# A change to a kernel

A Trainium2 kernel in Tile. Each change is traced through the code before it is run; then its result is given, and at the end why.

## The inputs

From the reference program:

~~~python
kernel_name = 'mk_adaln_attn_ffn_d2_seqx_r4_ca2e54'
~~~

The reference program's inputs, by name, type and shape:

~~~text
x: float32 [16, 256, 256]
fside_BxSxS_0: float32 [16, 256, 256]
itok_B_0_5: int32 [16]
itok_B_0_63: int32 [16]
condB_zX: float32 [16]
condB_zY: float32 [16]
condB_zR: float32 [16]
itok_B_0_15: int32 [16]
L0_cond_braak_embed: float32 [6, 256]
L0_attn_w_qkv: float32 [768, 256]
L0_attn_b_qkv: float32 [768]
L0_attn_w_out: float32 [256, 256]
L0_attn_b_out: float32 [256]
L0_cond2_W: float32 [64, 256, 256]
L0_cond2_b: float32 [64, 256]
L0_ffn_w_gate: float32 [704, 256]
L0_ffn_w_up: float32 [704, 256]
L0_ffn_w_down: float32 [256, 704]
L1_attn_g_norm: float32 [256]
L1_attn_W_qkv: float32 [256, 3072]
L1_attn_W_out: float32 [1024, 256]
L1_attn_pm: float32 [2, 16, 16, 64]
L1_cond2_fc1_w: float32 [1024, 256]
L1_cond2_fc1_b: float32 [1024]
L1_cond2_fc2_w: float32 [192, 1024]
L1_cond2_fc2_b: float32 [192]
L1_cond2_experts_w: float32 [16, 64, 1024]
L1_cond2_experts_b: float32 [16, 64]
L1_ffn_w_router: float32 [8, 256]
L1_ffn_W1: float32 [8, 1024, 256]
L1_ffn_b1: float32 [8, 1024]
L1_ffn_W2: float32 [8, 256, 1024]
L1_ffn_b2: float32 [8, 256]
L1_ffn_Ws1: float32 [1024, 256]
L1_ffn_bs1: float32 [1024]
L1_ffn_Ws2: float32 [256, 1024]
L1_ffn_bs2: float32 [256]
~~~

## The kernel

This version passes the check below. Parts that the changes do not touch are left out, as marked.

~~~python
import math
from contextlib import ExitStack
import numpy as np
import concourse.bacc as bacc
import concourse.bass as bass
import concourse.tile as tile
from concourse import mybir
from concourse.bass_utils import run_bass_kernel_spmd
from concourse.masks import make_causal_mask, make_identity
F32 = mybir.dt.float32
I32 = mybir.dt.int32
BF16 = mybir.dt.bfloat16
AF = mybir.ActivationFunctionType
ALU = mybir.AluOpType
AX = mybir.AxisListType
P = 128
S = 256
D = 256
H = 16
DH0 = 16
DH1 = 64
PM = 16
FF0 = 704
FF1 = 1024
NE = 8
TOPK = 2
BLOCK = 16
NEG = -1e30
EPS = float(np.finfo(np.float32).eps)
OUT_SCALE = 1.0 / math.sqrt(1 + TOPK / NE)
TT = 256
SPARE = NE // 2
REGION = 16
MAGIC = 1.5 * 2.0**22
class Ctx:
    pass
def mm(nc, out, pairs, start=True, stop=True):
    last = len(pairs) - 1
    for i, (lhsT, rhs) in enumerate(pairs):
        nc.tensor.matmul(out, lhsT, rhs, start=start and i == 0, stop=stop and i == last)
def bank(k):
    return k.ps.tile([P, 512], F32, name=f"bank{k.stream}", tag=f"bank{k.stream}")
def copies(k):
    k.turn = not k.turn
    return k.nc.scalar.copy if k.turn else k.nc.vector.tensor_copy
def setup(ctx, tc, a, n_batch):
    nc = tc.nc
    k = Ctx()
    k.nc, k.tc, k.a, k.B, k.turn, k.stream = nc, tc, a, n_batch, False, 0
    k.const = ctx.enter_context(tc.tile_pool(name="const", bufs=1))
    c = k.const
    k.ident = c.tile([P, P], F32, name="ident")
    make_identity(nc, k.ident)
    k.mask = c.tile([P, 2 * P], F32, name="mask")
    nc.gpsimd.memset(k.mask[:, :P], 0.0)
    make_causal_mask(nc, k.mask[:, P:], mask_val=NEG)
    k.idx = c.tile([64, 3, n_batch], I32, name="idx")
    k.onehot = c.tile([16, n_batch], F32, name="onehot")
    k.n_tiles = (TOPK * n_batch * S + NE * (TT - 1)) // TT
    dram = ctx.enter_context(tc.tile_pool(name="dram", bufs=1, space=bass.MemoryType.DRAM))
    k.ysort = dram.tile([NE * REGION * TT, D], F32, name="ysort")
    k.osort = dram.tile([k.n_tiles * TT, D], F32, name="osort")
    k.zero = c.tile([P, D], F32, name="zero")
    nc.gpsimd.memset(k.zero, 0.0)
    k.yd = [dram.tile([P, 2 * S], F32, name=f"yd{b}") for b in range(n_batch)]
    k.xd = [dram.tile([S, D], F32, name=f"xd{b}") for b in range(n_batch)]
    return k
def transposed(k, dst, blocks):
    nc = k.nc
    for i in range(0, len(blocks), 4):
        group = blocks[i : i + 4]
        w = [math.prod(x.shape[1:]) for x in group]
        pt = bank(k).rearrange("p (i t) -> p i t", t=P)
        for j, x in enumerate(group):
            nc.tensor.transpose(pt[: w[j], j, :], x, k.ident)
        j = 0
        while j < len(group):
            e = j
            while e < len(group) and w[e] == w[j]:
                e += 1
            copies(k)(dst[: w[j], i + j : i + e, :], pt[: w[j], j:e, :])
            j = e
class Op:
    def __init__(self, choices, outs, ins):
        self.choices, self.outs, self.ins = choices, outs, ins
        self.filler = False
COSTS = {"DVE": (0.15, 0.00105), "ACT": (0.16, 0.00083), "POOL": (0.30, 0.0016)}
HOP = 0.055
LANDING, MOVED = 3.2, 1.5
DRAIN, TAIL = 0.17, 0.25
SIDE = 0.125
TURN = 0.02
GAP = 0.6
AHEAD = 3
SWITCH = 2.6
EASE = 1.0
ORDER = {
    "PE": "f a m x e g y d b v s p k u gate up down fill",
    "DVE": "f a m x d e s v b y g p gate u up k down fill",
    "ACT": "f a m x e p v y b d g s k gate up u down fill",
    "POOL": "a f m x y e v d s g p up k u gate down b fill",
    "SP": "f a m x e v y d s g p k u gate up down b fill",
}
BANK_LATER = {"PE": None, "DVE": True, "ACT": False, "POOL": None, "SP": None}
def is_ap(x):
    return hasattr(x, "tensor") and hasattr(x, "shape")
def row_size(ap):
    return math.prod(ap.shape[1:])
def rows_of(op):
    if len(op.ins) < 2 or op.ins[0].shape[0] > 64:
        return None
    first, n = op.ins[0].start_partition() // 32, 1 + (op.ins[0].shape[0] > 32)
    return range(first, first + n), 0.15 + 0.02 * (n > 1) + row_size(op.ins[1]) * (0.0019 if n > 1 else 0.00165)
class Want:
    def __init__(self, free, ins):
        self.free, self.ins = free, ins
def in_psum(ap):
    return ap.tensor.name.startswith(("pair", "single"))
def on_chip(ap):
    return getattr(ap.tensor, "tag", None) is not None
class Unit:
    def __init__(self, name, engine):
        self.name, self.engine = name, engine
    def __getattr__(self, fn):
        call = getattr(self.engine, fn)
        def make(*args, **kw):
            aps = [x for x in args if is_ap(x)] + [v for n, v in kw.items() if is_ap(v) and n not in ("out", "accum_out")]
            outs = [kw[n] for n in ("out", "accum_out") if n in kw and is_ap(kw[n])]
            if "out" not in kw:
                outs.insert(0, aps.pop(0))
            cost = self.cost(fn, outs, aps) + SWITCH * (AF.Gelu in args)
            return Op([(self.name, cost, lambda: call(*args, **kw))], outs, aps)
        return make
    def cost(self, fn, outs, ins):
        if self.name == "SP":
            return 0.5
        if self.name == "PE":
            if fn == "transpose":
                return 0.109
            lhsT, rhs = ins
            rows, cols, t = lhsT.shape[0], row_size(lhsT), row_size(rhs) / 593
            if rows <= 64:
                return SIDE
            return max(t / 3.7, 0.1) if cols <= 32 else max(t / 1.5, 0.15) if cols <= 64 else t
        fixed, each = COSTS[self.name]
        n = max(row_size(x) for x in outs[:1] + ins)
        if fn == "reciprocal":
            each = 0.006
        if fn == "affine_select":
            fixed, each = 0.2, 0.00095
        if self.name == "ACT" and len(ins) > 1 and len(outs) == 1:
            fixed += 0.1
        if self.name == "DVE" and len(ins) > 1 and not any(in_psum(x) for x in outs + ins):
            each *= 1.4
        return fixed + each * n + (0.3 if len(outs) > 1 else 0)
def weave(streams):
    free, written, read, rings = {}, {}, {}, {}
    quarters = [0.0] * 4
    turn, narrow = None, False
    names = lambda aps: [x.tensor.name for x in aps]
    def ready(op, engine):
        t = 0.0
        for n in names(op.ins):
            when, by = written.get(n, (0.0, engine))
            t = max(t, when + (HOP if by != engine else 0.0))
        for x in op.outs:
            n = x.tensor.name
            before = [written.get(n), read.get(n)]
            ring = rings.get(getattr(x.tensor, "tag", None), [])
            if n not in ring and ring:
                bufs = x.tensor.bufs or x.tensor.tag_meta.bufs
                if len(ring) >= bufs:
                    before += [written.get(ring[-bufs]), read.get(ring[-bufs])]
            for p in before:
                if p and not (p[1] == engine and engine in ("SP", "PE")):
                    t = max(t, p[0] + (HOP if p[1] != engine else 0.0))
        return t
    def issue(op, choice, start):
        engine, cost, call = choice
        free[engine] = start + cost
        end = start + cost
        if engine == "SP":
            end += MOVED if on_chip(op.ins[0]) else LANDING
        if engine == "PE":
            part = rows_of(op)
            if part:
# ... lines 187 to 201 left out
    def least(want):
        return min(want.free, key=lambda x: ready(Op([], [x], []), "PE"))
    waiting = [[s, None, None] for s in streams]
    ranks = {e: {f"stage_{n}": i for i, n in enumerate(names.split())} for e, names in ORDER.items()}
    while waiting:
        best, moved, found = None, False, []
        for w in waiting:
# ... lines 209 to 217 left out
            if isinstance(w[1], Want):
                if not w[1].free:
                    continue
                op = Op([("PE", 0.0, None)], [least(w[1])], w[1].ins)
            else:
                op = w[1]
            for c in op.choices:
                start = max(ready(op, c[0]), free.get(c[0], 0.0))
                part = None
                if c[0] == "PE" and c[2]:
                    part = rows_of(op)
                    start = max(start, max(quarters[q] for q in part[0]) if part else max(quarters) - TAIL * narrow)
                    if w is not turn and not (part and narrow):
                        start += TURN
                late = GAP if op.filler else 0.0
                if c[0] == "DVE" and len(op.choices) > 1:
                    late += EASE
                late += 0.01 * (any(in_psum(x) for x in op.ins) == BANK_LATER[c[0]])
# ... lines 236 to 239 left out
        waiting = [w for w in waiting if w[0] is not None]
        if best is not None:
# ... lines 242 to 245 left out
            else:
                issue(w[1], c, start)
                if c[0] == "PE" and not w[1].filler:
                    turn, narrow = w, rows_of(w[1]) is not None
            w[1] = None
        else:
            assert moved, "all streams wait"
PAIRS = 2
class Stages:
    pass
def mm_(g, out, pairs, start=True, stop=True):
    last = len(pairs) - 1
    for i, (lhsT, rhs) in enumerate(pairs):
        yield g.pe.matmul(out, lhsT, rhs, start=start and i == 0, stop=stop and i == last)
def copy_(g, dst, src):
    a, v = g.act.copy(dst, src), g.dve.tensor_copy(dst, src)
    return Op(a.choices + v.choices, a.outs, a.ins)
def shifted_(g, dst, src, by):
    a, v = g.act.activation(dst, src, AF.Identity, bias=by), g.dve.tensor_scalar(dst, src, by, None, ALU.add)
    return Op(a.choices + v.choices, a.outs, a.ins)
def scaled_(g, t, by):
    a, v = g.act.activation(t, t, AF.Copy, scale=by), g.dve.tensor_scalar(t, t, by, None, ALU.mult)
    return Op(a.choices + v.choices, a.outs, a.ins)
def woven(k):
    nc, tc = k.nc, k.tc
    with ExitStack() as ctx:
        g = Stages()
        g.k, g.a, g.B, g.ident = k, k.a, k.B, k.ident
        g.pe, g.dve, g.act = Unit("PE", nc.tensor), Unit("DVE", nc.vector), Unit("ACT", nc.scalar)
        g.pool, g.sp = Unit("POOL", nc.gpsimd), Unit("SP", nc.sync)
        pool = lambda name, bufs, **kw: ctx.enter_context(tc.tile_pool(name=name, bufs=bufs, **kw))
# ... lines 277 to 279 left out
        g.attention0 = tc.tile_pool(name="sa", bufs=1, side="right")
        g.a_ = g.attention0.__enter__()
        space = bass.MemoryType.PSUM
        psum = pool("psum", 1, space=space)
        g.pairs = [psum.tile([P, 2, 512], F32, name=f"pair{i}") for i in range(PAIRS)]
        g.singles = [psum.tile([P, 512], F32, name=f"single{i}") for i in range(8 - 2 * PAIRS)]
        g.zT = {}
        g.v1, g.live, g.kT, g.qk, g.v = {}, {}, {}, {}, {}
# ... lines 288 to 290 left out
        with tc.manual_schedule():
            weave([globals()[f"stage_{n}"](g) for n in ORDER["PE"].split()])
def stage_fill(g):
    one = g.singles.pop()
    while g.done["A"] < 1:
        op = g.pe.matmul(one[:, :P], g.ident, g.ident, start=True, stop=True)
        op.filler = True
        yield op
    g.singles.append(one)
def load(g, pool, name, shape, src):
    t = pool.tile(shape, F32, name=name)
    return t, g.sp.dma_start(out=t, in_=src)
def row_of(g, src, which, b):
    i = g.k.nc.sync.value_load(g.k.idx[0:1, which, b : b + 1], min_val=0, max_val=src.shape[0] - 1)
    return src[bass.ds(i, 1)].to_broadcast([P, D])
def tile_a(g, n, name, bufs=1, tag=None):
    return g.a_.tile([P, n], F32, name=name, tag=tag or name, bufs=bufs)
def single(g, *ins):
    return (yield Want(g.singles, ins))
def pair(g, *ins):
    return (yield Want(g.pairs, ins))
def quad(g, *ins):
    yield lambda: not g.taking
    g.taking = True
    two = [(yield from pair(g, *ins)), (yield from pair(g, *ins))]
    g.taking = False
    return two
# ... lines 318 to 343 left out
def head_constants(g):
    small = lambda name, *shape: g.w.tile([P, *shape], F32, name=name)
    g.turn = []
    for name in ("cos0", "sin0", "nsin0"):
        t, w = getattr(g, name), small(f"{name}_qk", 2, 2, DH0 // 2)
        yield g.pool.tensor_scalar(w[:, :, 0, :], t, DH0**-0.5, None, ALU.mult)
        yield g.pool.tensor_copy(w[:, :, 1, :], t)
        g.turn.append(w)
    g.halves = small("halves", 2)
    yield g.dve.tensor_reduce(g.halves, g.ident.rearrange("p (g r d) -> p r g d", g=4, r=2), AX.XY, ALU.add)
def stage_m(g):
    for i in range(2 * g.B):
        yield lambda: g.done["J"] > i // 2 and g.done["T"] >= 2 * i - 1
        yield from heads_scores(g, i)
        g.done["M"] = i + 1
def stage_x(g):
    for i in range(2 * g.B):
        prob = {}
        for st in (1, 0):
            for jp in range(2):
                key = i, st, jp
                yield lambda: key in g.shifted
                prob[st, jp] = yield from heads_exponential(g, st, *g.shifted.pop(key))
        g.kT[i] = prob
        g.done["X"] = i + 1
def stage_e(g):
    for b in range(g.B):
        oT = g.a_.tile([P, 2, S], F32, name="b_oT", tag="b_oT")
# ... lines 372 to 377 left out
        for st in range(2):
# ... lines 379 to 385 left out
def fetch_c(g):
    k, a = g.k, g.a
    k.h0 = k.tc.tile_pool(name="moe_h0", bufs=1, side="right")
    w = k.h0.__enter__()
    k.early = {"hT0": w.tile([P, 8, 512], F32, name="hT0")}
    def get(name, shape, src):
        k.early[name] = t = w.tile(shape, F32, name=name)
        yield g.sp.dma_start(out=t, in_=src)
# ... lines 394 to 397 left out
    k.early["wr"] = wr = w.tile([P, 2, P + NE], F32, name="wr")
    yield g.sp.dma_start(out=wr[:, :, P:], in_=a["w_router"])
    g.done["C"] = 1
def stage_b(g):
# ... lines 402 to 412 left out
    bias2 = g.w.tile([P, g.B], F32, name="bias2")
# ... lines 414 to 419 left out
    held, ahead = [], iter(pieces)
    def fetch():
        b, j = next(ahead, (None, None))
        if b is None:
            return
        t = tile_l(g, [P, 2, P], "bw", AHEAD)
        f = slice(2 * (j % 4), 2 * (j % 4) + 2)
        if j < 8:
# ... lines 428 to 439 left out
    for b in range(g.B):
        yield lambda: g.done["L"] > b
        x = g.x.pop(b)
        xT = tile_l(g, [P, 2, S], "bx")
        one = yield from single(g, x)
        pt = one.rearrange("p (c s t) -> p c s t", c=2, s=2)
# ... lines 446 to 450 left out
        g.done["B"] = b + 1
        hT = tile_l(g, [P, 8, S], "bh")
        for f in range(8):
            yield from fetch()
# ... lines 455 to 474 left out
def hidden(k, blk):
    return k.early["hT0"] if blk % 2 == 0 else k.hp.tile([P, 8, 512], F32, name="hT", tag="hT")
def untwined(t):
    return t.rearrange("p c (t r) -> p c r t", r=2)
def twined(t):
    return t.rearrange("p c (r t) -> p c r t", r=2)
def fetch_a(g, b):
    a = g.a
    g.x[b] = g.xp.tile([P, 2, D], F32, name="x", tag="x")
    xT = g.a_.tile([P, 2, S], F32, name="xT", tag="xT")
    fT = g.a_.tile([P, 2, S], F32, name="fT", tag="fT")
    f = g.a_.tile([P, 2, D], F32, name="f", tag="f")
    e = g.a_.tile([P, D], F32, name="emb", tag="emb")
# ... lines 488 to 497 left out
def cross_attention(g, b):
    xT, fT, f, emb = g.io.pop(b)
    wide = lambda name: g.a_.tile([P, 2, S], F32, name=name, tag="aw", bufs=3)
    qT = wide("a_qT")
    yield g.pool.tensor_tensor(qT, xT, emb.unsqueeze(1).to_broadcast([P, 2, S]), ALU.add)
    e = wide("a_e")
    stat = tile_a(g, 4, "a_stat", 2)
    two = yield from pair(g, qT, fT)
    sc = two[:, :, :S]
    for st in range(2):
        yield from mm_(g, sc[:, st, :], [(qT[:, c, st * P : (st + 1) * P], fT[:, c, :]) for c in range(2)])
    yield g.dve.tensor_reduce(stat[:, 0:2], sc, AX.X, ALU.max, negate=True)
    for st in range(2):
        one = lambda i: stat[:, i + st : i + st + 1]
        yield g.act.activation(e[:, st, :], sc[:, st, :], AF.Exp, bias=one(0), accum_out=one(2))
    g.pairs.append(two)
    yield g.dve.reciprocal(stat[:, 2:4], stat[:, 2:4])
    for st in range(2):
        yield scaled_(g, e[:, st, :], stat[:, 2 + st : 3 + st])
    eT = wide("a_eT")
    one = yield from single(g, e)
    pt = one.rearrange("p (c s) -> p c s", c=2)
    for c in range(2):
        for st in range(2):
            yield g.pe.transpose(pt[:, c, st * P : (st + 1) * P], e[:, st, c * P : (c + 1) * P], g.ident)
    yield copy_(g, eT, pt)
    g.singles.append(one)
    one = yield from single(g, eT)
    po = one.rearrange("p (c s) -> p c s", c=2)
    for dc in range(2):
        yield from mm_(g, po[:, dc, :], [(f[:, c, dc * P : (dc + 1) * P], eT[:, c, :]) for c in range(2)])
    hT = wide("a_hT")
    yield copy_(g, hT, po)
    g.singles.append(one)
    return hT
def project_heads(g, b, hT):
    out = g.qk[b] = g.a_.tile([P, 2, 2 * D], F32, name="b_qk", tag="b_qk")
    v = g.v[b] = g.a_.tile([P, 2, D], F32, name="b_v", tag="b_v", bufs=2)
    for st in range(2):
        tok = slice(st * P, (st + 1) * P)
        pq = yield from pair(g, hT)
        yield from mm_(g, pq[:, 0, :], [(hT[:, c, tok], g.wqkv[:, c, 0 : 2 * D]) for c in range(2)])
        yield from mm_(g, pq[:, 1, :D], [(hT[:, c, tok], g.wqkv[:, c, 2 * D : 3 * D]) for c in range(2)])
        qk = tile_a(g, 2 * D, "b_raw")
        yield g.dve.tensor_tensor(qk, pq[:, 0, :], g.bqkv[:, 0 : 2 * D], ALU.add)
        yield g.dve.tensor_tensor(v[:, st, :], pq[:, 1, :D], g.bqkv[:, 2 * D : 3 * D], ALU.add)
        g.pairs.append(pq)
        wide = [P, 2, H, DH0 // 2]
        pairs = lambda t, r: t.rearrange("p (w n i r) -> p w n i r", w=2, i=DH0 // 2, r=2)[:, :, :, :, r]
        table = lambda t: t[:, st].unsqueeze(2).to_broadcast(wide)
        cos, sin, nsin = g.turn
        t1, t2 = (tile_a(g, 2 * D, name, 3, "aw") for name in ("b_t1", "b_t2"))
        for r in range(2):
            yield g.dve.tensor_tensor(pairs(t1, r), pairs(qk, r), table(cos), ALU.mult)
            yield g.dve.tensor_tensor(pairs(t2, r), pairs(qk, 1 - r), table(sin if r else nsin), ALU.mult)
        yield g.pool.tensor_tensor(out[:, st, :], t1, t2, ALU.add)
def row32(j, n):
    return slice(32 * j, 32 * j + n)
def heads_scores(g, i):
    b, c = divmod(i, 2)
    qk = g.qk[b]
    t = g.a_.tile([P, 2, S], F32, name="b_qkT", tag="b_qkT")
    one = yield from single(g, qk)
    pt = one.rearrange("p (i s) -> p i s", i=2)
    for which in range(2):
        for st in range(2):
            src = qk[:, st, which * D + c * P : which * D + (c + 1) * P]
            yield g.pe.transpose(pt[:, which, st * P : (st + 1) * P], src, g.ident)
    yield copy_(g, t, pt)
    g.singles.append(one)
    kd = g.a_.tile([P, 2, S], F32, name="b_diag", tag="b_diag")
    wide = [P, 2, S]
    yield g.pool.tensor_tensor(
        kd, t[:, 1, :].unsqueeze(1).to_broadcast(wide), g.halves.unsqueeze(2).to_broadcast(wide), ALU.mult
    )
    mask = g.k.mask[:, P:].unsqueeze(1).unsqueeze(1).to_broadcast([P, 2, 2, P])
    for st in (1, 0):
        n = (st + 1) * P
        four = yield from quad(g, t, kd)
        for j in range(4):
            rows = row32(j, 32)
            lhsT, rhs = t[rows, 0, st * P : (st + 1) * P], kd[rows, :, :n]
            yield g.pe.matmul(four[j // 2][:, j % 2, : 2 * n], lhsT, rhs, start=True, stop=True)
        stat = g.a_.tile([P, 3, 8], F32, name="b_stat", tag="b_stat", bufs=4)
        made = []
        for jp, two in enumerate(four):
            e = g.a_.tile([P, 4, n], F32, name=f"b_e{st}", tag=f"b_e{st}", bufs=2 + st)
            raw = two[:, :, : 2 * n].rearrange("p j (r k) -> p j r k", r=2)
            sc = e.rearrange("p (j r) k -> p j r k", r=2)
            yield g.dve.tensor_tensor(sc[:, :, :, n - P :], raw[:, :, :, n - P :], mask, ALU.add)
            if st:
                yield copy_(g, sc[:, :, :, :P], raw[:, :, :, :P])
            g.pairs.append(two)
            made.append(e)
        for jp, e in enumerate(made):
            own = stat[:, :, 4 * jp : 4 * jp + 4]
            yield g.dve.tensor_reduce(own[:, 0], e, AX.X, ALU.max, negate=True)
            g.shifted[i, st, jp] = e, own
def heads_exponential(g, st, e, own):
    n = (st + 1) * P
    for h in range(4):
        one = lambda w: own[:, w, h : h + 1]
        yield g.act.activation(e[:, h, :], e[:, h, :], AF.Exp, bias=one(0), accum_out=one(1))
    yield g.dve.reciprocal(own[:, 2], own[:, 1])
    yield g.pool.tensor_tensor(e, e, own[:, 2].unsqueeze(2).to_broadcast([P, 4, n]), ALU.mult)
    return e
def heads_values(g, b, c, prob, oT):
    v, turned = g.v[b], []
    for jp in range(2):
        t = g.a_.tile([P, 4, 3, P], F32, name="b_pT", tag="b_pT", bufs=2)
        e = prob[0, jp]
        one = yield from single(g, e)
        pt = one.rearrange("p (h q) -> p h q", h=4)
        for h in range(4):
            yield g.pe.transpose(pt[:, h, :], e[:, h, :], g.ident)
        yield copy_(g, t[:, :, 0, :], pt)
        g.singles.append(one)
        e = prob[1, jp]
        for h0 in (0, 2):
            one = yield from single(g, e)
            pt = one.rearrange("p (h k q) -> p h k q", h=2, k=2)
            for h in range(2):
                for kb in range(2):
                    yield g.pe.transpose(pt[:, h, kb, :], e[:, h0 + h, kb * P : (kb + 1) * P], g.ident)
            yield copy_(g, t[:, h0 : h0 + 2, 1:, :], pt)
            g.singles.append(one)
        g.done["T"] += 1
        turned.append(t.rearrange("p h k q -> p h (k q)"))
    po = yield from single(g, *turned, v)
    by_half = po.rearrange("p (r s) -> p r s", r=2)
    for kb in range(2):
        for j in range(4):
            lhsT = v[:, kb, c * P + 32 * j : c * P + 32 * (j + 1)]
            pT = turned[j // 2][:, 2 * (j % 2) : 2 * (j % 2) + 2, :]
            rhs = pT[:, :, S:] if kb else pT[:, :, :S]
            yield g.pe.matmul(by_half[row32(j, 32), :, kb * P :], lhsT, rhs, start=kb == 0, stop=kb == 1)
    which, own = lambda r: g.halves[:, r : r + 1], twined(oT[:, c : c + 1, :])
    first, other = untwined(by_half[:, 0:1, :]), untwined(by_half[:, 1:2, :])
    a = g.act.activation(own, first, AF.Copy, scale=which(0))
    d = g.dve.tensor_scalar(own, first, which(0), None, ALU.mult)
    yield Op(a.choices + d.choices, a.outs, a.ins)
    yield g.dve.scalar_tensor_tensor(own, other, which(1), own, ALU.mult, ALU.add)
    g.singles.append(po)
def stage_f(g):
    k, a = g.k, g.a
    regions = NE * REGION * TT // (2 * g.B)
    for b in range(g.B):
        yield lambda b=b: g.done["Y"] > b
        yield from feed_forward0(g, b)
        for i in (2 * b, 2 * b + 1):
            rows = k.ysort[i * regions : (i + 1) * regions, :].rearrange("(p r) d -> p r d", p=P)
            yield g.sp.dma_start(out=rows, in_=k.zero.unsqueeze(1).to_broadcast([P, regions // P, D]))
        g.done["F"] = b + 1
def stage_y(g):
    g.wc, g.yT = {}, {}
    yield lambda: hasattr(g, "wout0")
    yield from fetch_f(g, 0)
    yield lambda: g.done["W"] == 3
    for b in range(g.B):
        yield lambda b=b: g.done["A"] > b
        g.yT[b] = yield from conditioned_rows(g, b)
        if b + 1 < g.B:
            yield from fetch_f(g, b + 1)
        g.done["Y"] = b + 1
def fetch_f(g, b):
    wc = g.f_.tile([P, 2, D], F32, name="wc", tag="wc")
    bc = g.f_.tile([P, D], F32, name="bc", tag="bc")
    which = g.k.nc.sync.value_load(g.k.idx[0:1, 1, b : b + 1], min_val=0, max_val=63)
    yield g.sp.dma_start(out=wc, in_=g.a["cat_w"][bass.ds(which, 1)].rearrange("e p c h -> p (e c) h"))
    yield g.sp.dma_start(out=bc, in_=row_of(g, g.a["L0_cond2_b"], 1, b))
    g.wc[b] = wc, bc
def quantize(g, src, dst, n, rows=P, scratch=None):
# ... lines 670 to 672 left out
    scratch = scratch or (lambda tag, width: g.f_.tile([P, width], F32, name=tag, tag=tag))
# ... lines 674 to 702 left out
def scratch_l(g, wide, narrow):
    tags = dict(q_xn=wide[0], q_big=wide[1])
    shape = {"f_pT": [P, 4, P], "f_prob": [P, 2, 4, PM + P], "f_v": [P, 2, 4 * DH1]}
    bufs = {"f_pT": 3, "f_prob": 2, "f_v": 3}
    def tile_(tag, width):
        if tag not in tags:
            return tile_l(g, [P, width], f"{tag}_{narrow}")
        home = tags[tag]
        t = tile_l(g, shape[home], home, bufs[home])
        dims = " ".join("abc"[: len(shape[home]) - 1])
        return t.rearrange(f"p {dims} -> p ({dims})")
    return tile_
# ... lines 715 to 737 left out
def stage_gate(g):
    g.gateT = g.w.tile([P, 2, FF0], F32, name="gateT")
    raw = lambda: g.f_.tile([P, 2, D], F32, name="raw", tag="wide", bufs=3)
    yield from quant_rows(g, "L0_ffn_w_gate", g.gateT, raw, None)
    g.done["W"] += 1
def stage_up(g):
    g.upT = g.w.tile([P, 2, FF0], F32, name="upT")
    scratch = scratch_l(g, ("f_pT", "f_pT"), "up")
    yield from quant_rows(g, "L0_ffn_w_up", g.upT, lambda: tile_l(g, [P, 2, D], "f_v", 3), scratch)
    g.done["W"] += 1
def stage_down(g):
    g.downT = g.w.tile([P, 6, D], F32, name="downT")
    scratch = scratch_l(g, ("f_prob", "f_prob"), "down")
    for r in range(2):
        raw = g.f_.tile([P, FF0], F32, name="raw", tag="d_h")
        yield g.sp.dma_start(out=raw, in_=g.a["L0_ffn_w_down"][r * P : (r + 1) * P, :])
        g.done["R"] += r == 0
        yield from quantize(g, raw, raw, FF0, P, scratch)
        blocks = [raw[:, i : min(i + P, FF0)] for i in range(0, FF0, P)]
        yield from transposed_f(g, g.downT[:, :, r * P : (r + 1) * P], blocks)
    g.done["W"] += 1
def conditioned_rows(g, b):
    x, (wc, bc) = g.x[b], g.wc.pop(b)
    wide = lambda name: g.f_.tile([P, 2, S], F32, name=name, tag="wide", bufs=3)
# ... lines 762 to 767 left out
    py = one.rearrange("p (s d) -> p s d", s=2)
    for st in range(2):
# ... lines 770 to 777 left out
    def scratch(tag, width):
        if tag in spare:
            return spare[tag].rearrange("p c s -> p (c s)")
        return g.f_.tile([P, 2 * D // BLOCK], F32, name=f"{tag}_y", tag=f"{tag}_y")
# ... lines 782 to 784 left out
def feed_forward0(g, b):
# ... lines 786 to 788 left out
    for st in range(2):
        h = g.f_.tile([P, FF0], F32, name="d_h", tag="d_h")
        for i in range(2):
# ... lines 792 to 795 left out
            th = g.f_.tile([P, half], F32, name="d_th", tag="d_th")
# ... lines 797 to 806 left out
        hT = g.f_.tile([P, 6, P], F32, name="d_hT", tag="d_hT")
# ... lines 808 to 814 left out
def tile_l(g, shape, name, bufs=1, tag=None):
    return g.l_.tile(shape, F32, name=name, tag=tag or name, bufs=bufs)
def stage_p(g):
    k, a = g.k, g.a
    yield lambda: g.done["A"] > 0 and g.done["W"] == 3
    g.lap, one = g.w.tile([P, 2, P], F32, name="lap"), g.ident
# ... lines 821 to 831 left out
    idxf = g.w.tile([16, g.B], F32, name="idxf")
    yield g.dve.tensor_copy(idxf, k.idx[0:16, 2, :])
    yield g.dve.tensor_scalar(k.onehot, idxf, g.iota, None, ALU.is_equal)
    zc = g.w.tile([P, g.B], F32, name="zc")
# ... lines 836 to 845 left out
    g.pmo = g.w.tile([P, 2, D], F32, name="pmo")
    spare = lambda n: tile_l(g, [P, 2, 4, PM + P], "f_prob", 2).rearrange("p s j w -> p (s j w)")[:, : 4 * n]
    pmv = spare(S).rearrange("p (c w) -> p c w", c=2)
    yield g.sp.dma_start(out=pmv, in_=a["pmv"])
    turned = []
    for c in range(2):
        pmvT = tile_l(g, [P, 4, P], "f_pT", 3)
        one = yield from single(g, pmv)
        pt = one.rearrange("p (i t) -> p i t", i=4)
# ... lines 855 to 859 left out
    for c, pmvT in enumerate(turned):
        wo = spare(D).rearrange("p (i w) -> p i w", i=4)
        yield g.sp.dma_start(out=wo, in_=a["w_out1"][:, 4 * c : 4 * c + 4, :])
        one = yield from single(g, pmvT, wo)
        pm = one[:, :D]
        yield from mm_(g, pm, [(pmvT[:, i, :], wo[:, i, :]) for i in range(4)])
        yield copy_(g, g.pmo[:, c, :], pm)
        g.singles.append(one)
    g.keys = [g.w.tile([P, 2, 2, PM + P], F32, name=f"keys{n}") for n in range(4)]
    part = tile_l(g, [P, 2, S], "f_t1q").rearrange("p r s -> p (r s)")[:, : 8 * PM]
    part = part.rearrange("p (n a m) -> p n a m", n=4, a=2)
    for h in range(4):
        for r in range(2):
            src = a["pmk"][row32(h, 32), :, r, h * PM : (h + 1) * PM]
            dst = part[64 * (h % 2) + r : 64 * (h % 2) + 64 : 2, :, h // 2, :]
            yield g.sp.dma_start(out=dst, in_=src)
    for n in range(4):
        yield g.pool.tensor_copy(g.keys[n][:, :, :, 0:PM], part[:, n].unsqueeze(2).to_broadcast([P, 2, 2, PM]))
    g.mhalf = g.w.tile([P, 2], F32, name="mhalf")
    yield g.pool.memset(g.mhalf, -0.5)
# ... lines 880 to 882 left out
    for i in range(4 * g.B):
        yield lambda: g.done["D"] > i // 4 and i < g.done["S"] + 2
        q = g.queries[i] = tile_l(g, [P, 2, S], "f_q", 2)
        move = lambda half, a, src: g.sp.dma_start(out=q[half, a, :], in_=src)
        w = yield from turned4(g, i, w, 0, DH1**-0.5, move)
        g.done["P"] = i + 1
def stage_k(g):
    yield lambda: g.done["Z"]
    by_seg = lambda t: t.rearrange("p (s t) -> p s t", s=2)
    w = yield from fetch_p(g, 0, 1)
    for i in range(4 * g.B):
        yield lambda: g.done["D"] > i // 4 and i < g.done["S"] + 4
        keys = g.keys[i % 4]
        move = lambda half, a, src: g.sp.dma_start(out=keys[half, a, :, PM:], in_=by_seg(src))
        w = yield from turned4(g, i, w, 1, None, move)
        g.done["K"] = i + 1
def stage_d(g):
    yield lambda: g.done["Z"]
    for b in range(g.B):
        yield lambda b=b: g.done["F"] > b and min(g.done[c] for c in "PKU") >= 4 * b - 4
        g.zT[b] = yield from diffuse(g, b)
        g.done["D"] = b + 1
def diffuse(g, b):
# ... lines 906 to 909 left out
    for st in range(2):
        yield g.pe.matmul(ply[:, st, :], g.lap[:, st, :], y[:, 1 - st, :], start=True, stop=True)
    lx, u = tile_l(g, [P, 2, D], "e_lx"), tile_l(g, [P, 2, D], "e_u")
    yield g.pool.tensor_tensor(lx[:, :, 1 : D - 1], y[:, :, 0 : D - 2], y[:, :, 2:D], ALU.add)
    yield g.pool.tensor_tensor(lx[:, :, 0:1], y[:, :, 1:2], y[:, :, 1:2], ALU.add)
# ... lines 915 to 919 left out
    g.singles.append(one)
    ms = tile_l(g, [P, 2], "e_ms", 2)
    for st in range(2):
        yield g.act.activation(lx[:, st, :], u[:, st, :], AF.Square, accum_out=ms[:, st : st + 1])
    yield g.dve.tensor_scalar(ms, ms, 1.0 / D, EPS, ALU.mult, ALU.add)
    yield g.pool.tensor_tensor(ms, ms, g.mhalf, ALU.pow)
    for st in range(2):
        yield g.dve.tensor_scalar(u[:, st, :], u[:, st, :], ms[:, st : st + 1], None, ALU.mult)
    zT = tile_l(g, [P, 2, S], "e_zT", 2)
    one = yield from single(g, u)
    pt = one.rearrange("p (c t) -> p c t", c=2)
    for c in range(2):
        for st in range(2):
# ... lines 933 to 938 left out
def fetch_p(g, n, which):
    w = tile_l(g, [P, 2, 2 * P], "wq" if not which else "wk")
    cols = slice((8 * which + 2 * n) * P, (8 * which + 2 * n + 2) * P)
    yield g.sp.dma_start(out=w, in_=g.a["w_qk1"][:, :, cols])
    return w
def stage_u(g):
    yield lambda: g.done["Z"]
    wv = None
    for i in range(4 * g.B):
        yield lambda: g.done["D"] > i // 4 and i < g.done["V"] + 3
        if i == 0:
            wv = yield from fetch_u(g, 0)
        v = tile_l(g, [P, 2, 4 * DH1], "f_v", 3)
        zT = g.zT[i // 4]
        one = yield from single(g, wv, zT)
        pv = one.rearrange("p (s d) -> p s d", s=2)
        for st in range(2):
            yield from mm_(g, pv[:, st, :], [(zT[:, c, st * P : (st + 1) * P], wv[:, c, :]) for c in range(2)])
        if i + 1 < 4 * g.B:
            wv = yield from fetch_u(g, (i + 1) % 4)
        yield copy_(g, v, pv)
        g.singles.append(one)
        g.v1[i] = v
        g.done["U"] = i + 1
def fetch_u(g, n):
    wv = tile_l(g, [P, 2, 4 * DH1], "wv")
    yield g.sp.dma_start(out=wv, in_=g.a["w_v1"][:, :, n * 4 * DH1 : (n + 1) * 4 * DH1])
    return wv
def turned4(g, i, w, which, scale, move):
    zT, name = g.zT[i // 4], "qk"[which]
    one = yield from single(g, w, zT)
    pq = one.rearrange("p (r t) -> p r t", r=2)
    for r in range(2):
        yield from mm_(g, pq[:, r, :], [(w[:, c, r * P : (r + 1) * P], zT[:, c, :]) for c in range(2)])
    if i + 1 < 4 * g.B:
        w = yield from fetch_p(g, (i + 1) % 4, which)
    t1, t2 = tile_l(g, [P, 2, S], f"f_t1{name}"), tile_l(g, [P, 2, S], f"f_t2{name}")
    for t, by in ((t1, g.cos1), (t2, g.sin1)):
        table = by.unsqueeze(1).to_broadcast([P, 2, S])
        if scale is None:
            yield g.dve.tensor_tensor(t, pq, table, ALU.mult)
        else:
            yield g.dve.scalar_tensor_tensor(t, pq, scale, table, ALU.mult, ALU.mult)
    g.singles.append(one)
    yield g.pool.tensor_tensor(t1[:, 0, :], t1[:, 0, :], t2[:, 1, :], ALU.subtract)
    yield g.pool.tensor_tensor(t1[:, 1, :], t1[:, 1, :], t2[:, 0, :], ALU.add)
    for a in range(2):
        for r in range(2):
            yield move(slice(r, P, 2), a, t1[64 * a : 64 * a + 64, r, :])
    return w
def stage_s(g):
    for i in range(4 * g.B):
        yield lambda: min(g.done["P"], g.done["K"]) > i and g.done["VT"] > i - 2
        g.scored[i] = yield from scores4(g, g.queries.pop(i), g.keys[i % 4])
        g.done["S"] = i + 1
def stage_g(g):
    for i in range(4 * g.B):
        yield lambda: g.done["S"] > i and g.done["V"] > i - 2
        g.live[i] = yield from exponentials4(g, i % 4, *g.scored.pop(i))
        g.done["G"] = i + 1
def fetch_v(g, n):
    g.wo = tile_l(g, [P, 2, D], "wo")
    yield g.sp.dma_start(out=g.wo, in_=g.a["w_out1"][:, 2 * n : 2 * n + 2, :])
def stage_v(g):
    yield lambda: g.done["Z"]
    yield from fetch_v(g, 0)
    for i in range(4 * g.B):
        yield lambda: g.done["G"] > i and g.done["U"] > i
        b, n = divmod(i, 4)
        yield from values4(g, n, b, g.v1.pop(i), *g.live.pop(i))
        g.done["V"] = i + 1
        if n == 3:
            yield g.sp.dma_start(out=g.k.xd[b].rearrange("(p s) d -> p s d", p=P), in_=g.x[b])
            g.done["L"] = b + 1
def scores4(g, q, keys):
    prob = tile_l(g, [P, 2, 4, PM + P], "f_prob", 2)
    stat = tile_l(g, [P, 3, 2, 4], "f_stat", 2)
    mx = stat[:, 0]
    w = PM + P
    mask = g.k.mask[:, P - PM :].unsqueeze(1).unsqueeze(1).to_broadcast([P, 2, 2, w])
    by_head = lambda t: t.rearrange("p (a j) w -> p j a w", a=2)
    for st in range(2):
        two = yield from pair(g, q, keys)
        sc = two[:, :, : 2 * w]
        raw = sc.rearrange("p j (a w) -> p j a w", a=2)
        for a in range(2):
            for j in range(2):
                rows = slice(64 * j, 64 * j + 64)
                lhsT, rhs = q[rows, a, st * P : (st + 1) * P], keys[rows, a, st]
                yield g.pe.matmul(raw[:, j, a, :], lhsT, rhs, start=True, stop=True)
        yield g.dve.tensor_tensor(by_head(prob[:, st]), raw, mask, ALU.add)
        g.pairs.append(two)
    for st in range(2):
        yield g.dve.tensor_reduce(mx[:, st], prob[:, st], AX.X, ALU.max, negate=True)
    return prob, stat
def exponentials4(g, n, prob, stat):
    if n % 2 == 0:
        g.pm = tile_l(g, [P, 2, 8, PM], "f_pm", 2)
    pm = g.pm[:, :, 4 * (n % 2) : 4 * (n % 2) + 4, :]
    mx, sums, rinv = (stat[:, i] for i in range(3))
    for st in range(2):
        for j in range(4):
            one = lambda t: t[:, st, j : j + 1]
            x = prob[:, st, j, :]
            yield g.act.activation(x, x, AF.Exp, bias=one(mx), accum_out=one(sums))
    yield g.dve.reciprocal(rinv, sums)
    for dst, src in ((pm, prob[:, :, :, 0:PM]), (prob[:, :, :, PM:], prob[:, :, :, PM:])):
        yield g.pool.tensor_tensor(dst, src, rinv.unsqueeze(3).to_broadcast(list(src.shape)), ALU.mult)
    return prob, g.pm
def values4(g, n, b, v, prob, pm):
    pT = []
    for st in range(2):
        t = tile_l(g, [P, 4, P], "f_pT", 3)
        one = yield from single(g, prob)
        pb = one.rearrange("p (j t) -> p j t", j=4)
        for j in range(4):
            yield g.pe.transpose(pb[:, j, :], prob[:, st, j, PM:], g.ident)
        yield copy_(g, t, pb)
        g.singles.append(one)
        pT.append(t)
    g.done["VT"] += 1
    one = yield from single(g, v, *pT)
    po = one.rearrange("p (c t) -> p c t", c=2)
    for c in range(2):
        for st in range(2):
            for i in range(2):
                out = po[i * DH1 : (i + 1) * DH1, c, st * P : (st + 1) * P]
                h = 2 * c + i
                yield g.pe.matmul(out, v[:, st, h * DH1 : (h + 1) * DH1], pT[st][:, h, :], start=True, stop=True)
    oT, wo = tile_l(g, [P, 2, S], "f_oT"), g.wo
    yield copy_(g, twined(oT), untwined(po))
    g.singles.append(one)
    if n % 2 == 1:
        ppT = tile_l(g, [P, S], "f_ppT")
        one = yield from single(g, pm)
        pt = one[:, :S]
        for st in range(2):
            yield g.pe.transpose(pt[:, st * P : (st + 1) * P], pm[:, st].rearrange("p j n -> p (j n)"), g.ident)
        rows = lambda t: t.unsqueeze(1)
        yield copy_(g, twined(rows(ppT)), untwined(rows(pt)))
        g.singles.append(one)
    one = yield from single(g, oT)
    pp = one.rearrange("p (s d) -> p s d", s=2)
    for st in range(2):
        tok = slice(st * P, (st + 1) * P)
        pairs = [(oT[:, c, tok], wo[:, c, :]) for c in range(2)]
        if n % 2 == 1:
            pairs.append((ppT[:, tok], g.pmo[:, n // 2, :]))
        yield from mm_(g, pp[:, st, :], pairs)
    if n < 3 or b + 1 < g.B:
        yield from fetch_v(g, (n + 1) % 4)
    yield g.dve.tensor_tensor(g.x[b], g.x[b], pp, ALU.add)
    g.singles.append(one)
def mixture(k, out):
    nc, tc, a = k.nc, k.tc, k.a
    B, NT = k.B, 2 * k.B
    with ExitStack() as ctx:
        k.ps = ctx.enter_context(tc.tile_pool(name="ps", bufs=4, space=bass.MemoryType.PSUM))
        keep = ctx.enter_context(tc.tile_pool(name="moe_keep", bufs=1))
        k.xs = keep.tile([P, NT, D], F32, name="xs")
        k.yT = keep.tile([P, 2, B * S], F32, name="yT")
        for b in range(B):
            load_x(k, b)
        k.hp = ctx.enter_context(tc.tile_pool(name="moe_h", bufs=1))
        k.p2 = ctx.enter_context(tc.tile_pool(name="moe_p2", bufs=2))
        k.b1, k.bs2, w1s, w2s, wr = (k.early[n] for n in ("b1", "bs2", "w1s", "w2s", "wr"))
        nc.vector.tensor_scalar(k.bs2, k.bs2, OUT_SCALE, None, ALU.mult)
        nc.vector.tensor_copy(wr[:, :, 0:P], k.ident.unsqueeze(1).to_broadcast([P, 2, P]))
        r = routing_state(k, keep)
        early = 4
        with tc.tile_pool(name="c2_p2", bufs=2) as p2:
            for blk in range(NT // 4):
                k.stream = blk % 2
                routed(k, p2, r, wr, blk)
                if blk % 2 and blk // 2 < early - 1:
                    shared_block(k, r, w1s, w2s, blk // 2)
        k.stream = 1
        plan_tiles(k, keep, r)
        shared_block(k, r, w1s, w2s, early - 1)
        ew = ctx.enter_context(tc.tile_pool(name="moe_w", bufs=2))
# ... lines 1119 to 1129 left out
def load_x(k, b):
    k.nc.sync.dma_start(out=k.yT[:, :, b * S : (b + 1) * S], in_=k.yd[b].rearrange("p (c s) -> p c s", c=2))
    k.nc.sync.dma_start(out=k.xs[:, 2 * b : 2 * b + 2, :], in_=k.xd[b].rearrange("(p s) d -> p s d", p=P))
# ... lines 1133 to 1149 left out
def expert_rows(k, pool, r, t):
    k.stream = t % 2
    nc, a = k.nc, k.a
    own = k.p2.tile([P, 10], F32, name="own_b1", tag="own_b1")
# ... lines 1154 to 1158 left out
    w1 = pool.tile([P, 2, FF1], F32, name="w1", tag="w1")
    w2 = pool.tile([P, 8, D], F32, name="w2", tag="w2")
    ys = k.p2.tile([P, 2, D], F32, name="ys", tag="ys")
# ... lines 1162 to 1164 left out
    b2 = k.p2.tile([P, D], F32, name="eb2", tag="eb2")
    nc.sync.dma_start(out=b2, in_=a["b2"][bass.ds(e, 1)].to_broadcast([P, D]))
    ysT = k.p2.tile([P, 2, TT], F32, name="ysT", tag="ysT")
# ... lines 1168 to 1173 left out
def expert_tiles(k, pool, r, tiles):
    nc = k.nc
    rows = expert_rows(k, pool, r, tiles[0])
    for t in tiles:
        ysT, w1, w2, b1, b2 = rows
        k.stream = t % 2
        hT = k.p2.tile([P, 8, TT], F32, name="ehT", tag="ehT")
# ... lines 1181 to 1190 left out
        o = k.p2.tile([P, 2, D], F32, name="eo", tag="eo")
        nc.vector.tensor_tensor(o, po, b2.unsqueeze(1).to_broadcast([P, 2, D]), ALU.add)
        nc.sync.dma_start(out=k.osort[t * TT : (t + 1) * TT, :].rearrange("(c p) d -> p c d", p=P), in_=o)
def combine(k, r, t, out):
    nc = k.nc
    x = k.xs[:, t, :]
    for i in range(TOPK):
        g = k.p2.tile([P, D], F32, name="got", tag="got", bufs=4)
# ... lines 1199 to 1203 left out
        )
        nc.vector.scalar_tensor_tensor(x, g, r.gate[:, i, t : t + 1], x, ALU.mult, ALU.add)
    nc.sync.dma_start(out=out[t // 2].rearrange("(p s) d -> p s d", p=P)[:, t % 2, :], in_=x)
class Routing:
    pass
def routing_state(k, keep):
    nc = k.nc
    NT = 2 * k.B
    r = Routing()
    r.hot = keep.tile([P, TOPK, NT, NE], F32, name="hot")
    r.rank = keep.tile([P, NT, NE], F32, name="rank")
    r.gate = keep.tile([P, TOPK, NT], F32, name="gate")
    r.seen = keep.tile([P, NT + 1, NE], BF16, name="seen")
    nc.gpsimd.memset(r.seen[:, 0, :], 0.0)
    r.earlier = keep.tile([P, P], BF16, name="earlier")
    nc.gpsimd.memset(r.earlier, 1.0)
    nc.gpsimd.affine_select(
        out=r.earlier,
        in_=r.earlier,
        compare_op=ALU.is_gt,
        fill=0.0,
        base=0,
        pattern=[[1, P]],
        channel_multiplier=-1,
    )
    r.all = keep.tile([P, P], BF16, name="all_ones")
    nc.gpsimd.memset(r.all, 1.0)
    r.base = keep.tile([P, NE], F32, name="region0")
    for e in range(NE):
        nc.gpsimd.memset(r.base[:, e : e + 1], float(e * REGION * TT))
    r.tri = keep.tile([P, NE, NE], F32, name="tri")
    nc.sync.dma_start(out=r.tri, in_=k.a["tri"].unsqueeze(0).to_broadcast([P, NE, NE]))
    return r
def route(k, r, pool, logits, ys, t0, n):
    nc = k.nc
    B_ = lambda t: t.unsqueeze(2).to_broadcast([P, n, NE])
    p = pool.tile([P, n, NE], F32, name="r_p", tag="r_p")
    st = pool.tile([P, n], F32, name="r_st", tag="r_st")
# ... lines 1242 to 1249 left out
    gt = pool.tile(wide, F32, name="r_gt", tag="r_gt")
    eq = pool.tile(wide, F32, name="r_eq", tag="r_eq")
# ... lines 1252 to 1255 left out
    place = pool.tile([P, n, NE], F32, name="r_place", tag="r_place")
    nc.vector.tensor_reduce(place, gt, AX.X, ALU.add)
    tmp = pool.tile([P, n, NE], F32, name="r_tmp", tag="r_tmp")
    for i in range(TOPK):
        hot = r.hot[:, i, t0 : t0 + n, :]
        nc.vector.tensor_scalar(hot, place, float(i), None, ALU.is_equal)
        nc.vector.tensor_tensor(tmp, hot, p, ALU.mult)
        nc.vector.tensor_reduce(r.gate[:, i, t0 : t0 + n], tmp, AX.X, ALU.add)
    nc.vector.tensor_scalar(r.gate[:, :, t0 : t0 + n], r.gate[:, :, t0 : t0 + n], OUT_SCALE, None, ALU.mult)
    sel = pool.tile([P, n, NE], BF16, name="r_sel", tag="r_sel")
    nc.vector.tensor_tensor(sel, r.hot[:, 0, t0 : t0 + n, :], r.hot[:, 1, t0 : t0 + n, :], ALU.add)
# ... lines 1267 to 1272 left out
    pos = pool.tile([P, TOPK, n], F32, name="r_pos", tag="r_pos")
    at = pool.tile([P, n, NE], F32, name="r_at", tag="r_at")
# ... lines 1275 to 1278 left out
    posi = pool.tile([P, TOPK, n], I32, name="r_posi", tag="r_posi")
# ... lines 1280 to 1288 left out
def plan_tiles(k, keep, r):
# ... lines 1290 to 1293 left out
    cnt = keep.tile([P, NE], F32, name="cnt")
    ci = keep.tile([P, NE], I32, name="cnt_i")
# ... lines 1296 to 1299 left out
    tmp = keep.tile([P, NE, NE], F32, name="pl_tmp")
    first = keep.tile([P, NE], F32, name="pl_first")
    end = keep.tile([P, NE], F32, name="pl_end")
# ... lines 1303 to 1308 left out
    r.used = keep.tile([P, 1], I32, name="pl_used")
    nc.vector.tensor_copy(r.used, end[:, NE - 1 : NE])
    nc.gpsimd.memset(end[:, NE - 1 : NE], float(n))
    idx = keep.tile([P, n], I32, name="pl_idx")
    nc.gpsimd.iota(idx, pattern=[[1, n]], base=0, channel_multiplier=0)
    t_ = keep.tile([P, n], F32, name="pl_t")
# ... lines 1315 to 1318 left out
    hot = keep.tile(wide, F32, name="pl_hot")
    low = keep.tile(wide, F32, name="pl_low")
# ... lines 1321 to 1323 left out
    ids = keep.tile([P, NE], I32, name="pl_ids")
    nc.gpsimd.iota(ids, pattern=[[1, NE]], base=0, channel_multiplier=0)
    idf = keep.tile([P, NE], F32, name="pl_idf")
    nc.vector.tensor_copy(idf, ids)
    tab = keep.tile([P, 2, n], F32, name="pl_tab")
    nc.vector.tensor_tensor(low, hot, ew(idf), ALU.mult)
    nc.vector.tensor_reduce(tab[:, 0, :], low, AX.X, ALU.add)
    off = keep.tile([P, NE], F32, name="pl_off")
# ... lines 1332 to 1336 left out
    r.table = keep.tile([P, 2, n], I32, name="pl_table")
    nc.vector.tensor_copy(r.table, tab)
    r.b1t = keep.tile([P, n, 8], F32, name="b1t")
    part = keep.tile([P, n, 8], F32, name="b1part")
# ... lines 1341 to 1348 left out
    pos = keep.tile([P, TOPK, NT], F32, name="pos_f")
# ... lines 1350 to 1352 left out
    r.pos_o = keep.tile([P, TOPK, NT], I32, name="pos_o")
    nc.vector.tensor_copy(r.pos_o, pos)
def routed(k, p2, r, wr, blk):
# ... lines 1356 to 1358 left out
    logits = p2.tile([P, 4, NE], F32, name="logits", tag="logits")
    part = p2.tile([P, 4, NE], F32, name="part", tag="part")
    ys = []
    for t4 in range(4):
        tok = slice(blk * 512 + t4 * P, blk * 512 + (t4 + 1) * P)
        py = bank(k)[:, : 2 * (P + NE)].rearrange("p (c w) -> p c w", c=2)
# ... lines 1365 to 1368 left out
        y = p2.tile([P, 2, P], F32, name="r_y", tag="r_y", bufs=5)
# ... lines 1370 to 1372 left out
def program(tc, a, out, n_batch):
    with ExitStack() as ctx:
        k = setup(ctx, tc, a, n_batch)
        woven(k)
        mixture(k, out)
        k.h0.__exit__(None, None, None)
def rows_first(w, parts=P):
    *lead, r, n = w.shape
    w = w.reshape(*lead, r // parts, parts, n)
    return np.ascontiguousarray(np.swapaxes(w, -3, -2))
def rotary(n, width):
    f32 = np.float32
    inv = (f32(1.0) / np.power(f32(10000.0), np.arange(0, width, 2, dtype=f32) / f32(width))).astype(f32)
    ang = np.arange(n, dtype=f32)[:, None] * inv[None, :]
    return np.cos(ang).astype(f32), np.sin(ang).astype(f32)
def tables():
# ... lines 1389 to 1391 left out
    t["cos1"] = np.ascontiguousarray(np.tile(cos.T, (4, 1)))
    t["sin1"] = np.ascontiguousarray(np.tile(sin.T, (4, 1)))
# ... lines 1394 to 1402 left out
def laid_out(i):
    a = {}
    same = (
        "x fside_BxSxS_0 itok_B_0_5 itok_B_0_63 itok_B_0_15 condB_zX condB_zY condB_zR L0_cond_braak_embed "
        "L0_attn_b_qkv L0_attn_b_out L0_cond2_b L0_ffn_w_gate L0_ffn_w_up L0_ffn_w_down L1_cond2_experts_b"
    )
# ... lines 1409 to 1421 left out
    a["w_out1"] = rows_first(i["L1_attn_W_out"])
    pm = i["L1_attn_pm"]
    pmk = np.zeros((4, DH1 // 2, 4, 2, 4, PM), pm.dtype)
    keys = pm[0].reshape(4, 4, PM, DH1 // 2, 2)
    for j in range(4):
        pmk[j, :, :, :, j, :] = keys[:, j].transpose(2, 0, 3, 1)
    a["pmk"] = pmk.reshape(P, 4, 2, 4 * PM)
    pmv = np.zeros((8, PM, 2, 8, DH1), pm.dtype)
    for h in range(8):
        pmv[h, :, :, h, :] = pm[1].reshape(2, 8, PM, DH1)[:, h].transpose(1, 0, 2)
    a["pmv"] = pmv.reshape(P, 2, 8 * DH1)
    a["fc1"] = rows_first(i["L1_cond2_fc1_w"].T)
# ... lines 1434 to 1446 left out
def kernel(**inputs):
# ... lines 1448 to 1451 left out
    for name, v in arrays.items():
        given[f"in_{name}"] = v
        aps[name] = nc.dram_tensor(f"in_{name}", v.shape, mybir.dt.from_np(v.dtype), kind="ExternalInput").ap()
    out = nc.dram_tensor("out_0", (n_batch, S, D), F32, kind="ExternalOutput").ap()
# ... lines 1456 to 1460 left out
~~~

## The check

Each version is built for the chip and then run in the instruction-level simulator with its race detector on. The run must end, and the outputs must be finite and agree with the reference within bounds. A version can fail by a data race, a semaphore race, a deadlock, NaN or inf, wrong values, a read of memory that it has not written, or a refusal by the build. The simulator fills memory that was never written with NaN and refuses most reads of bytes that still belong to an earlier tile. Tile gives a tile its slot at its first write; tiles of one tag take their slots in the order in which the code first writes them, while other ready work may be reordered; a deadlock over slots is found when the kernel is built.

## Change 1, to the kernel above

~~~diff
--- before.py
+++ after.py
@@ -95,9 +95,9 @@
 SWITCH = 2.6
 EASE = 1.0
 ORDER = {
-    "PE": "f a m x e g y d b v s p k u gate up down fill",
-    "DVE": "f a m x d e s v b y g p gate u up k down fill",
-    "ACT": "f a m x e p v y b d g s k gate up u down fill",
+    "PE": "f a m x b e g y d v s p k u gate up down fill",
+    "DVE": "f a m x b d e s v y g p gate u up k down fill",
+    "ACT": "f a m x b e p v y d g s k gate up u down fill",
     "POOL": "a f m x y e v d s g p up k u gate down b fill",
     "SP": "f a m x e v y d s g p k u gate up down b fill",
 }
@@ -581,7 +581,7 @@
         stat = g.a_.tile([P, 3, 8], F32, name="b_stat", tag="b_stat", bufs=4)
         made = []
         for jp, two in enumerate(four):
-            e = g.a_.tile([P, 4, n], F32, name=f"b_e{st}", tag=f"b_e{st}", bufs=2 + st)
+            e = g.a_.tile([P, 4, n], F32, name=f"b_e{st}", tag=f"b_e{st}", bufs=2)
             raw = two[:, :, : 2 * n].rearrange("p j (r k) -> p j r k", r=2)
             sc = e.rearrange("p (j r) k -> p j r k", r=2)
             yield g.dve.tensor_tensor(sc[:, :, :, n - P :], raw[:, :, :, n - P :], mask, ALU.add)
@@ -1033,7 +1033,7 @@
     return prob, stat
 def exponentials4(g, n, prob, stat):
     if n % 2 == 0:
-        g.pm = tile_l(g, [P, 2, 8, PM], "f_pm", 2)
+        g.pm = tile_l(g, [P, 2, 8, PM], "f_pm", 1)
     pm = g.pm[:, :, 4 * (n % 2) : 4 * (n % 2) + 4, :]
     mx, sums, rinv = (stat[:, i] for i in range(3))
     for st in range(2):
~~~

### Trace

1. The hunks, in order.
 - `ORDER`: `b` moves ahead of `e` in the PE, DVE and ACT rank strings. No memory is touched, but the order emitted by `weave` can change. `POOL` and `SP` are unchanged.
 - `heads_scores`: tag `b_e1` goes from 3 slots to 2 (`2 + st` becomes 2). `b_e0` stays at 2. Shapes stay [P,4,256] and [P,4,128].
 - `exponentials4`: tag `f_pm` goes from 2 slots to 1, shape [P,2,8,16], 1 KiB per partition.

2. `ORDER`. Every string still names each stage once, and `woven` builds its streams from `ORDER["PE"]`. Each string has f, a, m, x, b, e, g, y, d, v, s, p, k, u, gate, up, down and fill, so no rank lookup misses. Data needs are guarded by `g.done` gates and not by ranks. Matmul order inside one PSUM tile stays within one generator. What can change is any relation between stages that is kept by modelled time alone. The selection lines of `weave` are partly left out.

3. `b_e1`. Number its tiles 2i+jp. With 3 slots, tile 2i+1 replaces 2i-2, which is (i-1, jp 0). The gate `g.done["T"] >= 2 * i - 1` says exactly that its transposes were emitted. With 2 slots:
 - i=0: tiles 0 and 1 take fresh slots.
 - i=1: tile 2 replaces tile 0. The gate T>=1 covers that.
 - i=1: tile 3 replaces tile 1, whose reads come before T=2. The gate does not cover that.
 - i=5: tile 11 replaces tile 9, which needs T=10, while the gate gives 9.

4. Can the write of tile 3 be emitted before the transposes of tile 1? After T=1 the scores stream needs four transposes (0.44), a copy (about 0.6), the Pool product for `b_diag` (0.3+0.0016*512=1.12), four matmuls (0.5) and the jp 0 mask add (0.69). That is over 3 us. `heads_values` needs twelve transposes, about 1.3 us, plus singles and the last `prob` product. The margin is fair, but only the cost model holds it. `b_e0` tile 2i+1 has the same ungated relation later in the loop, so such a relation can hold in time.

5. `f_pm`. A tile is made at even n and filled over two trips. It is read at odd n by `g.pe.transpose(..., pm[:, st]...)` in `values4`. The gate in `stage_g` is `g.done["V"] > i - 2`, so V>=i-1.
 - i=0: the tile is made. i=1: the second half is written.
 - i=2: a new tile is first written by the Pool product. The gate gives V>=1, so `values4(0)` is done. The old tile is read in `values4(1)`, which needs V=2.
 - i=16 (middle): V>=15 means values 0..14 are done, and the reader is `values4(15)`.
 - Last even trip, i=4B-2: the reader is 4B-3, again one past the gate.
 With two slots the displaced reader was `values4(i-3)`, well inside the gate. The reduction removes that cover.

6. Does anything else order them? `ready` adds `read.get(ring[-bufs])`, which holds only reads already issued. A future transpose gives no delay. `stage_s` gates on `VT` > i-2, which also stops at values i-2. Nothing printed closes it.

7. Modelled times after V=i-1. The stream for i runs eight exponentials of 144 elements: 0.16+0.12+0.3=0.58 each, 4.6 us, then the reciprocal, so the Pool write comes near 5 us. `values4(i-1)` runs eight transposes (0.87), a copy (0.6), eight matmuls (1.2) and the `oT` copy (0.6) before the pm transposes, near 3.6 us with everything free. If trip i-1's products are still running when the exponentials of i start, add about 2.5 us (the Pool product over 1024 elements is 1.94), and the read falls after the write. Waiting for one of the singles, wanted by p, k, u, d and b as well, or for `g.done["U"] > i`, delays it too. The new ranks also let `b` go ahead of `v` on DVE and ACT. This repeats on every even i above 0.

8. What happens when the order turns? The new tile needs the only slot while its old owner still has readers emitted later under `tc.manual_schedule()`. Pool waits for a PE transpose behind it in the emitted order. PE work emitted between, such as scores on keys whose rotation came from `g.pool.tensor_tensor(t1...)`, can wait on Pool. That is a cycle over slots, found at the build. It is no stale read, because slot release waits for all accessors.

9. Sizes shrink, so space closes. Operands, engines and PSUM tiles are unchanged.

10. Weighing. The `f_pm` slot is the first suspect: its gate is one trip short on every even trip, with a thin modelled margin. `b_e1` is second, also one short, with more margin. A pass would rest on modelled time placing the pm transposes before the next Pool write, or on no circle closing where it does not, and on the same for `b_e1`. The forecast is a slot deadlock at build.

Verdict before the run: it deadlocks (chance of passing: 30 in 100).

### Result

The version deadlocked.

~~~text
DeadlockException: Deadlock detected!
Tile b_e1_2547 (needed by I-2548, InstTensorTensor from kernel.py::132) is waiting for a slot of tag 'b_e1' (without tag= or offset=, a tile's tag is its name) of pool 'sa' (bufs=2); all of that tag's slots are held by b_e1_2206, b_e1_2531.
Tile wo_2672 (needed by I-2673, InstDMACopy from kernel.py::132) is waiting for a slot of tag 'wo' (without tag= or offset=, a tile's tag is its name) of pool 'sl' (bufs=1); all of that tag's slots are held by wo_2357.
If the tiles on a line above must be live at the same time, raise bufs= for their tag or give some of them another tag.
  line 1456, in kernel: with tile.TileContext(nc) as tc:
~~~

## Trying a fix

Step 3 found it: b_e1_2547 matches a jp 1 tile, b_e1_2531 its jp 0 partner, and b_e1_2206 likely the previous trip's ungated jp 1 tile; wo_2672 behind wo_2357 is likely knock-on. The gate must reach 2 * i. Step 5's f_pm gate needs one more trip at even i.

~~~diff
--- before.py
+++ after.py
@@ -354,5 +354,5 @@
 def stage_m(g):
     for i in range(2 * g.B):
-        yield lambda: g.done["J"] > i // 2 and g.done["T"] >= 2 * i - 1
+        yield lambda: g.done["J"] > i // 2 and g.done["T"] >= 2 * i
         yield from heads_scores(g, i)
         g.done["M"] = i + 1
@@ -994,5 +994,5 @@
 def stage_g(g):
     for i in range(4 * g.B):
-        yield lambda: g.done["S"] > i and g.done["V"] > i - 2
+        yield lambda: g.done["S"] > i and g.done["V"] > i - 1 - i % 2
         g.live[i] = yield from exponentials4(g, i % 4, *g.scored.pop(i))
         g.done["G"] = i + 1
~~~

At T >= 2 * i every transpose of trip i-1 is emitted before either b_e tag is rewritten; at even i, V >= i puts the f_pm transposes first. Neither gate waits on its own trip, and no slot or byte is added. The risk is the shifted order: a left-out stage may rely on modelled time, or a hidden gate may close a circle. Passing is more likely than not. Chance of passing: 80 in 100.

The patched version passed the check.

The build and simulated run pass, not run on a chip. The patch cures the slot wait but over-orders: "The gate must reach 2 * i" holds only before the jp 1 write; jp 0 needs 2i-1. Holding the whole trip gives up overlapping its `b_qkT` and `b_diag` work with the last jp 1 transposes. "needs one more trip" for `f_pm` is unproven: no run tested that hunk alone, and it also delays even-trip exponentials.

## Why change 1 failed

A slot's new tile waits for the old tile's last reader. If its first write is emitted before that reader, the build deadlocks when the reader cannot be reached until the write has gone. The message shows the wait for the slot; it does not print which instruction closes the circle. `stage_m` starts a trip by `g.done["T"]`, which `heads_values` raises after each jp's transposes. Before the change the third `b_e1` slot protected these lines: tile 2i+1 displaced tile 2i-2, whose transposes the gate at 2i-1 covers. With two slots it displaces tile 2i-1, whose transposes count only at T = 2i, and `tc.manual_schedule()` keeps whatever order `weave` emits.

On a chip. The build stops while the instructions are being ordered, so no program exists and nothing reaches a chip.

The trace in hindsight. The outcome, a deadlock, was called rightly with the wrong cause ranked first. Step 3's "The gate does not cover that" and its T = 10 against 9 at i=5 stand when recounted.

Step 4's "The margin is fair" is false as a ground for ranking: the modelled gap of 3.35 us against 1.31 us of transposes leaves out when `weave` selects them, and the build stopped on this tag.

Step 10 ranks wrongly in "The `f_pm` slot is the first suspect" and "`b_e1` is second": the message names `b_e1`, not `f_pm`. Step 5's gate count is right, but a missing gate does not by itself show that the order turns. The patched version keeps `f_pm` at 1 slot and the new ranks, but it also moves that gate, so its pass does not settle whether `f_pm` would have stopped the build. Steps 4 and 7 guessed times across left-out lines of `weave` and `stage_e`.

Step 9's "Operands, engines and PSUM tiles are unchanged" claims too much. `copy_` offers both ACT and DVE, and `least` picks among the free PSUM tiles by modelled time, so both choices can move with the order.

To carry over. When a change lowers `bufs` for a tag in a hand-ordered schedule, recount which earlier tile each new one displaces and check that a gate or the order of the code puts that tile's last reader first. Where nothing does, the build rests on the order that happens to be emitted, and a margin from the cost model does not prove that order.
